# A change to a kernel

A Trainium2 kernel in raw Bass. Each change is traced through the code before it is run; then its result is given, and at the end why.

## The inputs

From the reference program:

~~~python
kernel_name = 'mk_gnn_preln_d2_gnn_r8_c0dd5c'
~~~

The reference program's inputs, by name, type and shape:

~~~text
x: float32 [12500, 96]
src: int32 [400000]
dst: int32 [400000]
edge_attr_32: float32 [400000, 32]
L0_gnn_W0: float32 [2, 96, 96]
L0_gnn_b0: float32 [2, 96]
L0_gnn_W1: float32 [2, 96, 96]
L0_gnn_b1: float32 [2, 96]
L0_gnn_W2: float32 [2, 192, 96]
L0_gnn_b2: float32 [2, 96]
L1_gnn_mW1: float32 [128, 96]
L1_gnn_mb1: float32 [96]
L1_gnn_mW2: float32 [96, 96]
L1_gnn_mb2: float32 [96]
L1_gnn_gW1: float32 [128, 96]
L1_gnn_gb1: float32 [96]
L1_gnn_gW2: float32 [96, 1]
L1_gnn_gb2: float32 [1]
L1_gnn_uW1: float32 [192, 96]
L1_gnn_ub1: float32 [96]
L1_gnn_uW2: float32 [96, 96]
L1_gnn_ub2: float32 [96]
L1_gnn_ln_g: float32 [96]
L1_gnn_ln_b: float32 [96]
~~~

## The kernel

This version passes the check below. Parts that the changes do not touch are left out, as marked.

~~~python
import concourse.bass as bass
from concourse import mybir
from contextlib import ExitStack
F32 = mybir.dt.float32
I32 = mybir.dt.int32
ALU = mybir.AluOpType
ACT = mybir.ActivationFunctionType
AX = mybir.AxisListType
N, E, D, ED = 12500, 400000, 96, 32
D1 = D + 1
P = 128
EPS = 1e-5
UNROLL = 5
TILES = 5
CE = TILES * P
CHUNKS = E // CE
BODIES = CHUNKS // UNROLL
WIN_BITS = 6
WIN = 1 << WIN_BITS
ROUNDS_MAX = (N - 1) // WIN + 1
NB = 100
BL = 5
GN = NB * BL
GROUPS = N // GN
GBODIES = GROUPS // UNROLL
assert CHUNKS * CE == E and BODIES * UNROLL == CHUNKS and GBODIES * UNROLL * GN == N
RING5, BACK5 = [0, 1, 2, 3, 4], [5, 5, 5, 5, 5]
RING2, BACK2 = [0, 1, 0, 1, 0], [1, 3, 2, 2, 2]
RING1, BACK1 = [0] * 5, [1] * 5
CREDIT = 5
def free_at(count, back):
    return count + (CREDIT + 1 - back)
def done_at(count):
    return count + (CREDIT + 1)
def skewed(eng, bodies, before, stages):
    most = max(skew for _, skew in stages)
    peeled = max(1, -(-most // UNROLL))
    def emit(first, k, skew, stage):
        back = -(-max(skew - k, 0) // UNROLL)
        body = first - back if back else first
        kk = k - skew + UNROLL * back
        total = body + before if before is not None else body
        stage(body * UNROLL + kk, kk, total * UNROLL + kk, total)
    for item in range(peeled * UNROLL):
        for stage, skew in stages:
            if item >= skew:
                emit(item // UNROLL, item % UNROLL, skew, stage)
    with eng.Fori(peeled, bodies) as b:
        for k in range(UNROLL):
            for stage, skew in stages:
                emit(b, k, skew, stage)
    for item in range(most):
        for stage, skew in stages:
            if item < skew:
                emit(bodies + item // UNROLL, item % UNROLL, skew, stage)
def gnn(nc, x, src, dst_tiles, dst_rows, edge_t, W0T, b0, W1T, b1, W2, b2, mW1, mb1, mW2T, mb2,
# ... lines 57 to 59 left out
    with ctx:
        def sb(name, shape, dt=F32):
            return ctx.enter_context(nc.sbuf_tensor(name, shape, dt))
        feat = sb("feat", [D1, N])
        sums = sb("sums", [P, N + WIN])
        dst_rel = sb("dst_rel", [P, CHUNKS * TILES])
        start0 = sb("start0", [1, CHUNKS])
        start_f = sb("start_f", [1, CHUNKS])
        start_i = sb("start_i", [1, CHUNKS], I32)
        rounds_i = sb("rounds_i", [P, 1], I32)
        rounds_w = sb("rounds_w", [P, 1])
        ident = sb("ident", [P, P])
        window = sb("window", [P, WIN])
        wa = sb("wa", [D1, 2, D])
        wb = sb("wb", [D1, 2, D])
        w_pre = sb("w_pre", [D1, 2 * D])
        w_edge = sb("w_edge", [ED, 2 * D])
        wu_self = sb("wu_self", [D1, D])
        wu_sum = sb("wu_sum", [D1, D])
        uw2 = sb("uw2", [D, D])
        ub2_col = sb("ub2_col", [D, 1])
        gw2_row = sb("gw2_row", [P, D])
        gb2_half = sb("gb2_half", [P, 1])
        lng_row = sb("lng_row", [NB, D])
        lnb_row = sb("lnb_row", [NB, D])
        eps_col = sb("eps_col", [NB, 1])
        idx = sb("idx", [P, 5, TILES], I32)
        got = sb("got", [P, 5, TILES * 2 * D])
        hot = sb("hot", [P, 5, TILES, WIN])
        msg = sb("msg", [P, 5, TILES, D1])
        edge_room = sb("edge_room", [P, 5, CE])
        edge = edge_room[0:ED, :, :]
        zz = sb("zz", [P, 5, TILES])
        gate = sb("gate", [P, 5, TILES])
        spare = edge_room[0:NB, :, 0:BL * D].rearrange("p k (b f) -> p k b f", f=D)
        xin = sb("xin", [NB, 5, BL, D])
        row = sb("row", [NB, 5, BL, D])
        def semaphores(own):
            used = []
            def name(n):
                used.append(nc.alloc_semaphore(name=n))
                return used[-1]
            def clear():
                nc.clear_and_free_semaphores(used)
                nc.all_engine_barrier()
            own.callback(clear)
            return (lambda *list_: [name(n) for n in list_]), (lambda n: [name(f"{n}{k}") for k in range(5)])
        passed = ctx.enter_context(nc.semaphore("passed"))
        def hold(eng):
            eng.sem_inc(passed, 1)
        def node_rows(table, g):
            return table[bass.ds(g * GN, GN), :].rearrange("(b p) f -> p b f", p=NB)
        def columns(t, rows, g):
            return t[0:rows, bass.ds(g * GN, GN)]
        def over(col, width=D):
            return col.unsqueeze(2).broadcast_to([NB, BL, width])
        def node_norm_first():
            with ExitStack() as own:
                names, slots = semaphores(own)
                def ps(name, shape):
                    return own.enter_context(nc.psum_tensor(name, shape, F32))
                def tmp(name, shape, dt=F32):
                    return own.enter_context(nc.sbuf_tensor(name, shape, dt))
                w0t = tmp("w0t", [D, 2, D1])
                w1t = tmp("w1t", [D, 2, D1])
                mw2t = tmp("mw2t", [D, D1])
                w2a = tmp("w2a", [D, 2, D])
                w2b = tmp("w2b", [D, 2, D])
                uw1b = tmp("uw1b", [D, D])
                b2r = tmp("b2r", [1, 2, D])
                last_row = tmp("last_row", [1, D1])
                lo = tmp("lo", [BODIES, UNROLL])
                hi = tmp("hi", [BODIES, UNROLL])
                starts = tmp("starts", [P, CHUNKS])
                window_i = tmp("window_i", [P, WIN], I32)
                widest = tmp("widest", [P, 4])
                widest_i = tmp("widest_i", [P, 2], I32)
                dst_i = got[:, :, :].rearrange("p a b -> p (a b)")[:, 0:CHUNKS * TILES].bitcast(I32)
                dst_c = sums[0:BODIES, 0:UNROLL * CE].bitcast(I32).rearrange("p (u e) -> p u e", u=UNROLL)
                his = hot[:, 0:2, :, :].rearrange("p a b c -> p (a b c)")[:, 0:CHUNKS]
                stat = tmp("n0_stat", [NB, 5, BL, 6])
                mean_var = tmp("n0_mv", [NB, 5, BL, 2])
                std = tmp("n0_std", [NB, 5, BL])
                shift = tmp("n0_shift", [NB, 5, BL])
# ... lines 144 to 152 stand in the diff
                     "stat_done", "var_done", "std_done", "rstd_done", "norm_done", "row_done",
                     "turned", "row_free", "feat_done")))
                loads = [(w_pre[0:D, 0:D], mW1[0:D, :]), (w_pre[0:D, D:2 * D], gW1[0:D, :]),
                         (w_pre[D:D1, 0:D], mb1), (w_pre[D:D1, D:2 * D], gb1),
                         (w_edge[:, 0:D], mW1[D:D + ED, :]), (w_edge[:, D:2 * D], gW1[D:D + ED, :]),
                         (wu_self[0:D, :], uW1[0:D, :]), (wu_self[D:D1, :], ub1),
                         (uw1b[:, :], uW1[D:2 * D, :]), (uw2[:, :], uW2), (ub2_col[:, :], ub2),
                         (gw2_row[:, :], gW2.partition_broadcast(P)),
                         (gb2_half[:, :], gb2.partition_broadcast(P)),
                         (lng_row[:, :], ln_g.partition_broadcast(NB)),
                         (lnb_row[:, :], ln_b.partition_broadcast(NB)),
                         (mw2t[:, 0:D], mW2T), (mw2t[:, D:D1], mb2)]
                for i in range(2):
                    loads += [(w0t[:, i, 0:D], W0T[i]), (w0t[:, i, D:D1], b0[i]),
                              (w1t[:, i, 0:D], W1T[i]), (w1t[:, i, D:D1], b1[i]),
                              (w2a[:, i, :], W2[i, 0:D, :]), (w2b[:, i, :], W2[i, D:2 * D, :]),
                              (b2r[:, i, :], b2[i])]
                block = own.enter_context(nc.Block())
                @block.sync
                def _(sp):
                    sp.sem_inc(row_free, CREDIT)
                    def load(g, k, count, body):
                        sp.wait_ge(row_done, free_at(count, BACK5[k]))
                        sp.dma_start(xin[:, k, :, :], node_rows(x, g)).then_inc(x_ready[k], 16)
                    def store(g, k, count, body):
                        sp.wait_ge(row_done, done_at(count))
                        sp.dma_start(node_rows(rows_h, g), row[:, k, :, :]).then_inc(row_stored[k], 16)
                    def stored(g, k, count, body):
                        sp.wait_ge(row_stored[k], 16 * (body + 1))
                        sp.sem_inc(row_free, 1)
                    skewed(sp, GBODIES, None, [(load, 0), (store, 3), (stored, 4)])
                @block.gpsimd
                def _(pool):
                    pool.memset(ident[:, :], 0.0).then_inc(sel_set, 1)
                    pool.wait_ge(sel_set, 1)
                    pool.affine_select(out=ident[:, :], in_=ident[:, :], compare_op=ALU.not_equal,
                                       fill=1.0, base=0, pattern=[[-1, P]], channel_multiplier=1)\
                        .then_inc(sel_set, 1)
                    pool.iota(window_i[:, :], pattern=[[1, WIN]], base=0, channel_multiplier=0)\
# ... lines 192 to 197 stand in the diff
                    pool.wait_ge(ext_out, 32)
                    flat = extents.rearrange("a b u -> a (b u)")
# ... lines 200 to 215 stand in the diff
                        for b in range(BL):
                            dve.bn_stats(stat[:, k, b, :], xin[:, k, b, :]).then_inc(stat_done, 1)
                        dve.wait_ge(stat_done, count * BL + BL)
                        hold(dve)
                        for b in range(BL):
                            i = dve.bn_aggr(mean_var[:, k, b, :], stat[:, k, b, :])
                        i.then_inc(var_done, 1)
                    def shifts(g, k, count, body):
                        dve.wait_ge(std_done, done_at(count))
                        dve.reciprocal(std[:, k, :], std[:, k, :]).then_inc(rstd_done, 1)
                        dve.wait_ge(rstd_done, count + 1)
                        dve.wait_ge(row_done, free_at(count, BACK5[k]))
# ... lines 228 to 239 stand in the diff
                    dve.tensor_copy(start_f[:, :], starts[0:1, :]).then_inc(wide, 1)
                    dve.tensor_copy(start_i[:, :], starts[0:1, :]).then_inc(wide, 1)
                    dve.wait_ge(wide, 4)
                    dve.tensor_reduce(widest[:, 0:1], his, AX.X, ALU.max).then_inc(wide, 1)
                    dve.wait_ge(wide, 5)
                    dve.tensor_copy(widest_i[:, 0:1], widest[:, 0:1]).then_inc(wide, 1)
                    dve.wait_ge(wide, 6)
                    dve.tensor_scalar(widest_i[:, 1:2], widest_i[:, 0:1], WIN_BITS, None,
                                      ALU.arith_shift_right).then_inc(wide, 1)
                    dve.wait_ge(wide, 7)
                    dve.tensor_scalar(widest[:, 1:2], widest_i[:, 1:2], 1.0, None, ALU.add).then_inc(wide, 1)
                    dve.wait_ge(wide, 8)
                    dve.tensor_copy(rounds_i[:, :], widest[:, 1:2]).then_inc(wide, 1)
                    dve.tensor_scalar(rounds_w[:, :], widest[:, 1:2], float(WIN), None, ALU.mult)\
                        .then_inc(wide, 1)
                    dve.wait_ge(wide, 10)
                    dve.wait_ge(tiles_in, 16)
                    dve.tensor_tensor(dst_rel[:, :].rearrange("p (c t) -> p c t", t=TILES),
                                      dst_i.rearrange("p (c t) -> p c t", t=TILES),
                                      starts[:, :].unsqueeze(2).broadcast_to([P, CHUNKS, TILES]),
                                      ALU.subtract).then_inc(rel_done, 1)
                    dve.wait_ge(rel_done, 1)
                @block.scalar
                def _(act):
                    for to, of in loads:
# ... lines 265 to 272 stand in the diff
                        act.activation(std[:, k, :], mean_var[:, k, :, 1], ACT.Sqrt,
                                       bias=eps_col[:, :]).then_inc(std_done, 1)
                    def relu(g, k, count, body):
                        act.wait_ge(norm_done, done_at(count))
                        act.wait_ge(row_free, free_at(count, BACK5[k]))
                        for b in range(BL):
# ... lines 279 to 289 stand in the diff
                    for n, to in enumerate((wa[:, 0, :], wa[:, 1, :], wb[:, 0, :], wb[:, 1, :], wu_sum[:, :])):
                        act.activation(to, p_w[:, n, 0:D], ACT.Copy).then_inc(w_out, 1)
                    act.wait_ge(w_out, 5)
                    act.wait_ge(halved, 1)
                @block.tensor
                def _(pe):
                    pe.wait_ge(sel_set, 2)
                    def turn(g, k, count, body):
                        pe.wait_ge(row_done, done_at(count))
                        pe.wait_ge(feat_done, free_at(count, BACK2[k]))
                        for b in range(BL):
                            i = pe.transpose(p_t[:, RING2[k], b * NB:(b + 1) * NB], row[:, k, b, :],
                                             ident[0:NB, 0:NB])
# ... lines 303 to 309 stand in the diff
                        pe.matmul(p_w[:, 2 + i, 0:D], w0t[:, i, :], w2b[:, i, :], start=True, stop=True)
                    pe.matmul(p_w[:, 4, 0:D], mw2t[:, :], uw1b[:, :], start=True, stop=True).then_inc(w_mul, 1)
        def load_indices(sp, name, idx_ready, gathered, more=None):
            rounds = sp.value_load(rounds_i[0:1, 0:1], min_val=1, max_val=ROUNDS_MAX)
            for k in range(UNROLL):
                sp.dma_start(idx[:, k, :], src[k]).then_inc(idx_ready[k], 16)
                if more:
                    more(k, k, None)
            with sp.Fori(0, rounds) as r:
                with sp.Fori(1, BODIES) as b:
                    for k in range(UNROLL):
                        sp.wait_ge(gathered[k], (r * BODIES + b) * (16 * TILES))
                        sp.dma_start(idx[:, k, :], src[bass.ds(b * UNROLL + k, 1)].rearrange(
                            "c p t -> (c p) t")).then_inc(idx_ready[k], 16)
                        if more:
                            more(b * UNROLL + k, k, (r * BODIES + b) * UNROLL + k)
                for k in range(UNROLL):
                    sp.wait_ge(gathered[k], (r * BODIES + BODIES) * (16 * TILES))
                    sp.dma_start(idx[:, k, :], src[k]).then_inc(idx_ready[k], 16)
                    if more:
                        more(k, k, (r * BODIES + BODIES) * UNROLL + k)
            for k in range(UNROLL):
                sp.wait_ge(idx_ready[k], rounds * (16 * BODIES) + 16)
                hold(sp)
        def gather_rows(pool, table, width, pitch, idx_ready, gathered, free):
            rounds = pool.value_load(rounds_i[0:1, 0:1], min_val=1, max_val=ROUNDS_MAX)
            with pool.Fori(0, rounds) as r:
                with pool.Fori(0, BODIES) as b:
                    for k in range(UNROLL):
                        body = r * BODIES + b
                        pool.wait_ge(idx_ready[k], body * 16 + 16)
                        hold(pool)
                        pool.wait_ge(free, body * UNROLL + (k + 1))
                        hold(pool)
                        for t in range(TILES):
                            pool.indirect_dma_start(
                                got[:, k, t * pitch:t * pitch + width], None, table,
                                bass.IndirectOffsetOnAxis(idx[:, k, t:t + 1], axis=0))\
                                .then_inc(gathered[k], 16)
        def one_hot(dve, chunk, k):
            rel = dst_rel[:, bass.ds(chunk * TILES, TILES)].unsqueeze(2).broadcast_to([P, TILES, WIN])
            cols = window[:, :].unsqueeze(1).broadcast_to([P, TILES, WIN])
            return dve.tensor_tensor(hot[:, k, :, :], rel, cols, ALU.is_equal)
        def add_window(dve, chunk, p_seg_slot, start_reg):
            dve.reg_load(start_reg, start_i[0:1, bass.ds(chunk, 1)])
            start = dve.snap(start_reg, min_val=0, max_val=N)
            where = sums[0:D1, bass.ds(start, WIN)]
            return dve.tensor_tensor(where, where, p_seg_slot, ALU.add)
        def move_windows(dve, moved, r):
            dve.tensor_scalar(dst_rel[:, :], dst_rel[:, :], float(-WIN), None, ALU.add).then_inc(moved, 1)
            dve.tensor_scalar(start_f[:, :], start_f[:, :], float(WIN), None, ALU.add).then_inc(moved, 1)
            dve.wait_ge(moved, r * 3 + 2)
            dve.tensor_scalar(start_i[:, :], start_f[:, :], float(N), None, ALU.min).then_inc(moved, 1)
            dve.wait_ge(moved, r * 3 + 3)
            hold(dve)
        def restore_windows(dve, back):
            dve.tensor_scalar(dst_rel[:, :], dst_rel[:, :], rounds_w[:, 0:1], None, ALU.add).then_inc(back, 1)
            dve.tensor_copy(start_f[:, :], start0[:, :]).then_inc(back, 1)
            dve.tensor_copy(start_i[:, :], start0[:, :]).then_inc(back, 1)
            dve.wait_ge(back, 3)
        def linear_pass(name, table):
            with ExitStack() as own:
                names, slots = semaphores(own)
                p_seg = own.enter_context(nc.psum_tensor(name + "_seg", [D1, 5, 512], F32))
                idx_ready, gathered = slots(name + "_idx_ready"), slots(name + "_gathered")
                hot_done, seg_done, added, zeroed, moved, back = names(
                    name + "_hot_done", name + "_seg_done", name + "_added", name + "_zeroed",
                    name + "_moved", name + "_back")
                block = own.enter_context(nc.Block())
                def rows_of(k):
                    return got[:, k, 0:TILES * D1].rearrange("p (t f) -> p t f", f=D1)
                @block.sync
                def _(sp):
                    load_indices(sp, name, idx_ready, gathered)
                @block.gpsimd
                def _(pool):
                    gather_rows(pool, table, D, D1, idx_ready, gathered, seg_done)
                @block.tensor
                def _(pe):
                    pe.sem_inc(seg_done, CREDIT)
# ... lines 390 to 392 left out
                    with pe.Fori(0, rounds) as r:
# ... lines 394 to 401 left out
                        skewed(pe, BODIES, r * BODIES, [(segment, 0)])
                @block.vector
                def _(dve):
                    dve.sem_inc(added, CREDIT)
                    rounds = dve.value_load(rounds_i[0:1, 0:1], min_val=1, max_val=ROUNDS_MAX)
                    start_reg = dve.alloc_register(name + "_start")
                    for k in range(5):
                        i = dve.memset(rows_of(k)[:, :, D:D1], 1.0)
# ... lines 410 to 413 left out
                    with dve.Fori(0, rounds) as r:
# ... lines 415 to 422 left out
                        skewed(dve, BODIES, r * BODIES, [(hots, 0), (add, 1)])
                        move_windows(dve, moved, r)
                    restore_windows(dve, back)
                    dve.wait_ge(added, rounds * CHUNKS + CREDIT)
                    hold(dve)
        def gated_pass(name, table):
            with ExitStack() as own:
                names, slots = semaphores(own)
                p_edge = own.enter_context(nc.psum_tensor(name + "_edge", [P, 2, 3, 512], F32))
                p_seg = own.enter_context(nc.psum_tensor(name + "_seg", [D1, 2, 512], F32))
# ... lines 433 to 461 left out
                def _(pe):
                    pe.sem_inc(seg_done, CREDIT)
                    rounds = pe.value_load(rounds_i[0:1, 0:1], min_val=1, max_val=ROUNDS_MAX)
                    with pe.Fori(0, rounds) as r:
                        def edges(chunk, k, count, body):
                            pe.wait_ge(edge_ready[k], body * 16 + 16)
                            pe.wait_ge(pre_done, free_at(count, BACK2[k]))
                            for t in range(TILES):
                                i = pe.matmul(p_edge[:, RING2[k], t // 2, t % 2 * 2 * D:(t % 2 + 1) * 2 * D],
# ... lines 471 to 473 left out
                        def segment(chunk, k, count, body):
# ... lines 475 to 477 left out
                            for t in range(TILES):
                                i = pe.matmul(p_seg[:, RING2[k], 0:WIN], msg[:, k, t, :], hot[:, k, t, :],
                                              start=t == 0, stop=t == TILES - 1)
                            i.then_inc(seg_done, 1)
                        skewed(pe, BODIES, r * BODIES, [(edges, 0), (segment, 3)])
                @block.scalar
                def _(act):
                    rounds = act.value_load(rounds_i[0:1, 0:1], min_val=1, max_val=ROUNDS_MAX)
                    with act.Fori(0, rounds) as r:
# ... lines 487 to 497 left out
                        skewed(act, BODIES, r * BODIES, [(gelus, 0), (tanh, 1)])
                @block.vector
                def _(dve):
                    dve.sem_inc(pre_done, CREDIT)
                    dve.sem_inc(z_done, CREDIT)
                    dve.sem_inc(added, CREDIT)
# ... lines 504 to 508 left out
                    with dve.Fori(0, rounds) as r:
                        def pre(chunk, k, count, body):
# ... lines 511 to 513 left out
                            dve.tensor_tensor(four, four, p_edge[:, RING2[k], 0:2, 0:4 * D], ALU.add)
                            one = got[:, k, 8 * D:10 * D]
                            dve.tensor_tensor(one, one, p_edge[:, RING2[k], 2, 0:2 * D], ALU.add)\
# ... lines 517 to 537 left out
                        def add(chunk, k, count, body):
# ... lines 539 to 541 left out
                            add_window(dve, chunk, p_seg[:, RING2[k], 0:WIN], start_reg).then_inc(added, 1)
                        skewed(dve, BODIES, r * BODIES,
# ... lines 544 to 546 left out
                    dve.wait_ge(added, rounds * CHUNKS + CREDIT)
                    hold(dve)
        def node_layer(name, layer, last):
            with ExitStack() as own:
# ... lines 551 to 558 left out
                y_t = tmp("y_t", [D, 2, GN])
                turned_s = tmp("turned_s", [D1, 2, GN])
                ring_p, back_p = (RING1, BACK1) if last else (RING2, BACK2)
# ... lines 562 to 573 left out
                (proj_done, y_t_done, y_done, stat_done, var_done, std_done, rstd_done, row_done,
                 row_free, turned, feat_done) = names(
                    *(name + n for n in ("proj_done", "y_t_done", "y_done", "stat_done", "var_done",
                                         "std_done", "rstd_done", "row_done", "row_free", "turned",
                                         "feat_done")))
# ... lines 579 to 588 left out
                def _(sp):
                    sp.sem_inc(row_free, CREDIT)
                    sp.sem_inc(mid_free, CREDIT)
# ... lines 592 to 597 left out
                    def mid_is_stored(g, k, count, body):
                        sp.wait_ge(mid_stored[k], body * 16 + 16)
                        sp.sem_inc(mid_free, 1)
# ... lines 601 to 606 left out
                    def row_is_stored(g, k, count, body):
                        sp.wait_ge(row_stored[k], body * 16 + 16)
                        sp.sem_inc(row_free, 1)
                    if last:
                        skewed(sp, GBODIES, None, [(load, 0), (row_is_stored, 7), (mid_is_stored, 3),
                                                   (store_mid, 2), (store_pre, 6)])
                    else:
                        skewed(sp, GBODIES, None, [(store_x1, 0), (row_is_stored, 1)])
                @block.tensor
                def _(pe):
                    pe.sem_inc(y_done, CREDIT)
                    pe.sem_inc(turned, CREDIT)
                    pe.sem_inc(pre_done, CREDIT)
                    def project(g, k, count, body):
                        pe.wait_ge(y_t_done, free_at(count, back_p[k]))
                        to = p_proj[:, ring_p[k], 0:GN]
                        pe.matmul(to, wa[:, layer, :], columns(feat, D1, g), start=True, stop=False)
                        pe.matmul(to, wb[:, layer, :], columns(sums, D1, g), start=False, stop=True)\
                            .then_inc(proj_done, 1)
                    def to_rows(g, k, count, body):
                        pe.wait_ge(y_t_done, done_at(count))
                        pe.wait_ge(y_used, free_at(count, BACK2[k]))
                        for b in range(BL):
                            i = pe.transpose(p_y[:, RING2[k], b * D:(b + 1) * D],
                                             y_t[:, RING2[k], b * NB:(b + 1) * NB], ident[0:D, 0:D])
                        i.then_inc(y_done, 1)
                    def turn(g, k, count, body):
                        pe.wait_ge(row_done, done_at(count))
                        pe.wait_ge(feat_done, free_at(count, BACK2[k]))
                        for b in range(BL):
                            i = pe.transpose(p_turn[:, RING2[k], b * NB:(b + 1) * NB], row[:, k, b, :],
                                             ident[0:NB, 0:NB])
                        i.then_inc(turned, 1)
                    def table(g, k, count, body):
                        pe.wait_ge(turned_kept, count + 1)
                        pe.wait_ge(pre_kept, free_at(count, 1))
                        for b in range(BL):
                            i = pe.matmul(p_pre[:, b // 2, b % 2 * 2 * D:(b % 2 + 1) * 2 * D],
                                          turned_s[:, RING2[k], b * NB:(b + 1) * NB], w_pre[:, :],
                                          start=True, stop=True)
                        i.then_inc(pre_done, 1)
                    if last:
                        pe.wait_ge(ones_set, 1)
                        hold(pe)
                        skewed(pe, GBODIES, None, [(to_rows, 1), (project, 0), (turn, 3), (table, 4)])
                    else:
                        skewed(pe, GBODIES, None, [(project, 0), (to_rows, 1), (turn, 2)])
                @block.scalar
                def _(act):
                    act.sem_inc(y_t_done, CREDIT)
                    act.sem_inc(std_done, CREDIT)
                    act.sem_inc(std2_done, CREDIT)
                    act.sem_inc(feat_done, CREDIT)
                    act.sem_inc(pre_kept, CREDIT)
                    if last:
                        act.sem_inc(row_done, CREDIT)
                    def copy_y(g, k, count, body):
                        act.wait_ge(proj_done, count + 1)
                        act.wait_ge(y_done, free_at(count, BACK2[k]))
                        act.activation(y_t[:, RING2[k], :], p_proj[:, ring_p[k], 0:GN], ACT.Copy)\
                            .then_inc(y_t_done, 1)
                    def root(g, k, count, body):
# ... lines 669 to 677 left out
                    def relu(g, k, count, body):
                        act.wait_ge(norm_done, done_at(count))
                        act.wait_ge(turned, free_at(count, BACK5[k]))
# ... lines 681 to 684 left out
                    def keep(g, k, count, body):
                        act.wait_ge(turned, done_at(count))
                        if last:
                            act.wait_ge(pre_done, free_at(count, BACK2[k]))
                            act.activation(turned_s[0:D, RING2[k], :], p_turn[:, RING2[k], 0:GN],
                                           ACT.Copy).then_inc(turned_kept, 1)
                        act.activation(columns(feat, D, g), p_turn[:, RING2[k], 0:GN], ACT.Copy)\
                            .then_inc(feat_done, 1)
                    def keep_pre(g, k, count, body):
# ... lines 694 to 696 left out
                        act.activation(four, p_pre[:, 0:2, 0:4 * D], ACT.Copy)
                        act.activation(got[0:NB, k, 8 * D:10 * D], p_pre[:, 2, 0:2 * D], ACT.Copy)\
                            .then_inc(pre_kept, 1)
                    if last:
                        skewed(act, GBODIES, None, [(root2, 2), (relu, 3), (root, 1), (keep, 4),
                                                    (keep_pre, 5), (copy_y, 0)])
                    else:
                        skewed(act, GBODIES, None, [(copy_y, 0), (root, 1), (keep, 2)])
                @block.vector
                def _(dve):
                    if last:
                        dve.sem_inc(mid_done, CREDIT)
                        dve.sem_inc(norm_done, CREDIT)
                        dve.memset(turned_s[D:D1, :, :], 1.0).then_inc(ones_set, 1)
                    else:
                        dve.sem_inc(row_done, CREDIT)
                    def statistics(g, k, count, body):
                        dve.wait_ge(y_done, done_at(count))
                        dve.wait_ge(std_done, free_at(count, BACK5[k]))
                        for b in range(BL):
                            dve.bn_stats(stat[:, k, b, :], p_y[:, RING2[k], b * D:(b + 1) * D])\
# ... lines 718 to 723 left out
                    def y_rows(k):
                        return p_y[:, RING2[k], 0:BL * D].rearrange("p (b f) -> p b f", f=D)
                    def scale(g, k, count, body):
# ... lines 727 to 729 left out
                        dve.wait_ge(turned, free_at(count, BACK5[k]))
# ... lines 731 to 763 left out
                    if last:
                        skewed(dve, GBODIES, None, [(normalise, 2), (residual, 1), (statistics, 0)])
                    else:
                        skewed(dve, GBODIES, None, [(scale, 1), (statistics, 0)])
        def node_update():
            with ExitStack() as own:
# ... lines 770 to 774 left out
                hidden = tmp("hidden", [D, 2, GN])
                upd = tmp("upd", [D, 2, GN])
# ... lines 777 to 791 left out
                def _(pool):
# ... lines 793 to 797 left out
                    skewed(pool, GBODIES, None, [(base, 0)])
                @block.sync
                def _(sp):
                    sp.sem_inc(out_free, CREDIT)
# ... lines 802 to 807 left out
                    def stored(g, k, count, body):
                        sp.wait_ge(out_stored[k], body * 16 + 16)
                        sp.sem_inc(out_free, 1)
                    skewed(sp, GBODIES, None, [(load, 0), (store, 3), (stored, 4)])
                @block.tensor
                def _(pe):
                    pe.sem_inc(down_done, CREDIT)
                    pe.sem_inc(y_done, CREDIT)
                    def up(g, k, count, body):
                        pe.wait_ge(gelu_done, free_at(count, BACK2[k]))
                        to = p_hidden[:, RING2[k], 0:GN]
                        pe.matmul(to, wu_self[:, :], columns(feat, D1, g), start=True, stop=False)
                        pe.matmul(to, wu_sum[:, :], columns(sums, D1, g), start=False, stop=True)\
                            .then_inc(up_done, 1)
                    def down(g, k, count, body):
                        pe.wait_ge(gelu_done, done_at(count))
                        pe.wait_ge(upd_done, free_at(count, BACK2[k]))
                        to = p_upd[:, RING2[k], 0:GN]
                        pe.matmul(to, uw2[:, :], hidden[:, RING2[k], :], start=True, stop=False)
                        pe.matmul(to, ident[0:D, 0:D], columns(feat, D, g), start=False, stop=True)\
                            .then_inc(down_done, 1)
                    def to_rows(g, k, count, body):
                        pe.wait_ge(upd_done, done_at(count))
                        pe.wait_ge(cent_done, free_at(count, BACK2[k]))
                        for b in range(BL):
                            i = pe.transpose(p_y[:, RING2[k], b * D:(b + 1) * D],
                                             upd[:, RING2[k], b * NB:(b + 1) * NB], ident[0:D, 0:D])
                        i.then_inc(y_done, 1)
                    skewed(pe, GBODIES, None, [(up, 0), (down, 1), (to_rows, 2)])
                @block.scalar
                def _(act):
                    act.sem_inc(gelu_done, CREDIT)
                    act.sem_inc(upd_done, CREDIT)
                    act.sem_inc(std_done, CREDIT)
                    def gelu(g, k, count, body):
                        act.wait_ge(up_done, count + 1)
                        act.wait_ge(down_done, free_at(count, BACK2[k]))
                        act.activation(hidden[:, RING2[k], :], p_hidden[:, RING2[k], 0:GN], ACT.Gelu)\
                            .then_inc(gelu_done, 1)
                    def copy_upd(g, k, count, body):
                        act.wait_ge(down_done, done_at(count))
                        act.wait_ge(y_done, free_at(count, BACK2[k]))
                        act.activation(upd[:, RING2[k], :], p_upd[:, RING2[k], 0:GN], ACT.Identity,
                                       bias=ub2_col[:, :]).then_inc(upd_done, 1)
                    def root(g, k, count, body):
# ... lines 853 to 856 left out
                    skewed(act, GBODIES, None, [(gelu, 0), (copy_upd, 1), (root, 3)])
                @block.vector
                def _(dve):
                    dve.sem_inc(cent_done, CREDIT)
                    dve.sem_inc(out_done, CREDIT)
                    def centre(g, k, count, body):
                        dve.wait_ge(y_done, done_at(count))
                        dve.wait_ge(std_done, free_at(count, BACK5[k]))
                        for b in range(BL):
                            dve.bn_stats(stat[:, k, b, :], p_y[:, RING2[k], b * D:(b + 1) * D])\
# ... lines 867 to 874 left out
                        for b in range(BL):
                            i = dve.scalar_tensor_tensor(
                                out=cent[:, k, b, :], in0=p_y[:, RING2[k], b * D:(b + 1) * D],
# ... lines 878 to 893 left out
                    skewed(dve, GBODIES, None, [(centre, 0), (finish, 2)])
# ... lines 895 to 936 left out
~~~

## The check

Each version is built for the chip and then run in the instruction-level simulator with its race detector on. The run must end, and the outputs must be finite and agree with the reference within bounds. A version can fail by a data race, a semaphore race, a deadlock, NaN or inf, wrong values, a read of memory that it has not written, or a refusal by the build. The simulator fills memory that was never written with NaN and refuses most reads of bytes that still belong to an earlier tile.

## Change 1, to the kernel above

~~~diff
--- before.py
+++ after.py
@@ -144,9 +144,10 @@
                 p_w = ps("p_w", [D1, 5, 512])
                 p_t = ps("n0_pt", [D, 2, 512])
                 (w_in, halved, w_mul, w_out, dst_in, tiles_in, iota_done, sel_set, ext_out, ext_in,
-                 min_done, wide, rel_done, consts) = names(
+                 min_done, wide, rel_done, consts, ones_done) = names(
                     "w_in", "halved", "w_mul", "w_out", "dst_in", "tiles_in", "iota_done", "sel_set",
-                    "ext_out", "ext_in", "min_done", "wide", "rel_done", "consts")
+                    "ext_out", "ext_in", "min_done", "wide", "rel_done", "consts",
+                    "ones_done")
                 x_ready, row_stored = slots("n0_x_ready"), slots("n0_stored")
                 (stat_done, var_done, std_done, rstd_done, norm_done, row_done, turned, row_free,
                  feat_done) = names(*("n0_" + n for n in (
@@ -192,6 +193,8 @@
                         .then_inc(iota_done, 1)
                     pool.dma_start(dst_c, dst_rows).then_inc(dst_in, 16)
                     pool.dma_start(dst_i, dst_tiles).then_inc(tiles_in, 16)
+                    pool.wait_ge(iota_done, 1)
+                    pool.memset(feat[D:D1, :], 1.0).then_inc(ones_done, 1)
                     pool.wait_ge(min_done, 2)
                     pool.dma_start(extents[0], lo[:, :]).then_inc(ext_out, 16)
                     pool.dma_start(extents[1], hi[:, :]).then_inc(ext_out, 16)
@@ -200,16 +203,22 @@
                     pool.dma_start(starts[:, :], flat[0:1, :].partition_broadcast(P)).then_inc(ext_in, 16)
                     pool.dma_start(his, flat[1:2, :].partition_broadcast(P)).then_inc(ext_in, 16)
                     pool.wait_ge(ext_in, 32)
-                    pool.wait_ge(tiles_in, 16)
+                    pool.wait_ge(ones_done, 1)
                 @block.vector
                 def _(dve):
                     dve.memset(last_row[:, :], 0.0).then_inc(consts, 1)
-                    dve.memset(feat[D:D1, :], 1.0).then_inc(consts, 1)
                     dve.memset(msg[:, :, :, D:D1], 1.0).then_inc(consts, 1)
                     dve.memset(eps_col[:, :], EPS).then_inc(consts, 1)
-                    dve.wait_ge(consts, 4)
+                    dve.wait_ge(consts, 3)
                     dve.memset(last_row[:, D:D1], 1.0).then_inc(consts, 1)
+                    dve.wait_ge(iota_done, 1)
+                    dve.tensor_copy(window[:, :], window_i[:, :]).then_inc(iota_done, 1)
+                    dve.wait_ge(iota_done, 2)
+                    dve.wait_ge(dst_in, 16)
+                    dve.tensor_reduce(lo[:, :], dst_c, AX.X, ALU.min).then_inc(min_done, 1)
+                    dve.tensor_reduce(hi[:, :], dst_c, AX.X, ALU.max).then_inc(min_done, 1)
                     dve.sem_inc(norm_done, CREDIT)
+                    dve.sem_inc(feat_done, CREDIT)
                     def statistics(g, k, count, body):
                         dve.wait_ge(x_ready[k], 16 * (body + 1))
                         dve.wait_ge(std_done, free_at(count, BACK5[k]))
@@ -228,12 +237,11 @@
                         dve.scalar_tensor_tensor(out=shift[:, k, :], in0=mean_var[:, k, :, 0],
                                                  scalar=-1.0, in1=std[:, k, :], op0=ALU.mult,
                                                  op1=ALU.mult).then_inc(norm_done, 1)
-                    skewed(dve, GBODIES, None, [(statistics, 0), (shifts, 1)])
-                    dve.wait_ge(iota_done, 1)
-                    dve.tensor_copy(window[:, :], window_i[:, :]).then_inc(iota_done, 1)
-                    dve.wait_ge(dst_in, 16)
-                    dve.tensor_reduce(lo[:, :], dst_c, AX.X, ALU.min).then_inc(min_done, 1)
-                    dve.tensor_reduce(hi[:, :], dst_c, AX.X, ALU.max).then_inc(min_done, 1)
+                    def keep(g, k, count, body):
+                        dve.wait_ge(turned, count + 1)
+                        dve.tensor_copy(columns(feat, D, g), p_t[:, RING2[k], 0:GN])\
+                            .then_inc(feat_done, 1)
+                    skewed(dve, GBODIES, None, [(statistics, 0), (shifts, 1), (keep, 3)])
                     dve.wait_ge(ext_in, 32)
                     dve.tensor_tensor(his, his, starts[:, :], ALU.subtract).then_inc(wide, 1)
                     dve.tensor_copy(start0[:, :], starts[0:1, :]).then_inc(wide, 1)
@@ -265,8 +273,7 @@
                         act.dma_start(to, of).then_inc(w_in, 16)
                     act.sem_inc(std_done, CREDIT)
                     act.sem_inc(row_done, CREDIT)
-                    act.sem_inc(feat_done, CREDIT)
-                    act.wait_ge(consts, 5)
+                    act.wait_ge(consts, 4)
                     def root(g, k, count, body):
                         act.wait_ge(var_done, count + 1)
                         act.wait_ge(norm_done, free_at(count, BACK5[k]))
@@ -279,11 +286,7 @@
                             i = act.activation(row[:, k, b, :], xin[:, k, b, :], ACT.Relu,
                                                scale=std[:, k, b:b + 1], bias=shift[:, k, b:b + 1])
                         i.then_inc(row_done, 1)
-                    def keep(g, k, count, body):
-                        act.wait_ge(turned, count + 1)
-                        act.activation(columns(feat, D, g), p_t[:, RING2[k], 0:GN], ACT.Copy)\
-                            .then_inc(feat_done, 1)
-                    skewed(act, GBODIES, None, [(root, 0), (relu, 1), (keep, 2)])
+                    skewed(act, GBODIES, None, [(root, 0), (relu, 1)])
                     act.wait_ge(w_in, 16 * len(loads))
                     act.mul(gb2_half[:, :], gb2_half[:, :], 0.5).then_inc(halved, 1)
                     act.wait_ge(w_mul, 1)
@@ -303,7 +306,7 @@
                         i.then_inc(turned, 1)
                     skewed(pe, GBODIES, None, [(turn, 0)])
                     pe.wait_ge(w_in, 16 * len(loads))
-                    pe.wait_ge(consts, 5)
+                    pe.wait_ge(consts, 4)
                     for i in range(2):
                         pe.matmul(p_w[:, i, 0:D], w1t[:, i, :], w2a[:, i, :], start=True, stop=False)
                         pe.matmul(p_w[:, i, 0:D], last_row[:, :], b2r[:, i, :], start=False, stop=True)
~~~

### Trace

1. Hunks in diff order.
 - Names: one new semaphore `ones_done`.
 - Pool: after the `dst_c`/`dst_i` loads, a wait on `iota_done` and a memset of `feat[D:D1, :]` (partition 96, 12500 fp32) that increments `ones_done`. The closing wait changes from `tiles_in` to `ones_done`.
 - Vector prologue: the feat memset goes and `consts` drops from 5 to 4. The `window` copy and the `lo`/`hi` reductions move ahead of the norm loop, with a new wait `iota_done >= 2`. `feat_done` credit is added.
 - Vector loop: `keep` (reads `p_t`, writes `feat`) is added at skew 3, and the old tail lines are removed.
 - Scalar: the `feat_done` credit and `keep` are removed, and `consts` becomes 4.
 - Tensor: `consts` becomes 4.

2. `consts`. The vector engine now issues memsets of `last_row`, `msg` and `eps_col` (3 increments), waits for 3, then memsets `last_row[:, D:D1]` for a total of 4. Scalar waits 4 before `Sqrt` reads `eps_col`. Tensor waits 4 before reading `last_row`. No 5 remains in the printed lines. The overlapping `last_row` writes stay ordered by the wait for 3. Closed.

3. `iota_done`. The iota raises it to 1. The vector copy waits for 1 and raises it to 2. Can the pool's new wait for 1 be met by the wrong increment? The copy's increment cannot exist before the iota's, so value 1 always implies the iota. The vector wait for 2 needs both. Nothing on pool before the `dst_in` and `tiles_in` issues waits on vector, so moving the vector wait for `dst_in` ahead of the loop closes no cycle.

4. Early reductions. `dve.wait_ge(dst_in, 16)` precedes both reads of `dst_c`, which lies in `sums[0:125, 0:3200]`. CHUNKS is 625 and BODIES 125, so `lo` is [125, 5]. Pool waits `min_done >= 2` before storing `lo` and `hi`, then `ext_out` 32, then loads `starts` and `his`. These loads can now run during the norm loop. `his` lies in `hot` and `starts` is its own tensor; the loop touches `xin`, `row`, `stat`, `mean_var`, `std`, `shift`, `p_t`, `feat`, `eps_col` and `ident`. No overlap. Vector still waits `ext_in` 32 before reading them, and the `wide` counts 4 to 10 are unchanged.

5. Removed `pool.wait_ge(tiles_in, 16)`. The reader of `dst_i` is the vector subtraction, which keeps `dve.wait_ge(tiles_in, 16)`. So the load's completion is still seen within the block by an engine that ends in `rel_done`. Closed.

6. Pool memset of `feat`. It is an SBUF write, which pool may do; the Trainium skill's GPSIMD page lists memset among its operations and forbids only PSUM. Start partition 96 is the start of core 6's range. Vector `keep` writes `feat[0:96]`, partitions 0 to 95, so the two are disjoint. No printed line of this block reads the ones row. Pool ends on `ones_done`, so the memset has finished before pool leaves the block. The shared port costs time only.

7. Vector `keep` operands. `p_t[:, RING2[k], 0:GN]` is 96 partitions by 500 fp32, inside one 512-column bank, and vector may read PSUM. The destination is `columns(feat, D, g)` with a loop-derived offset; `one_hot` already uses such an offset on vector. For g = 24 the columns are 12000 to 12499, inside N = 12500. In the loop, skew 3 gives k = 0: back 1, kk = 2 of the prior body; k = 3: kk = 0 of the current one. The tail emits items 22, 23 and 24. All 25 are covered.

8. PSUM slots. Tensor waits `feat_done >= count + 6 - back`. With credit 5, item 5 (back 1) needs 10, so keeps 0..4 are done; slot 0 was last used by item 4. Item 6 (back 3) needs 9, so keeps 0..3; slot 1 was last used by item 3. Item 7 (back 2) needs keeps 0..5, and slot 0's last user is 5. A bank is therefore not rewritten during vector's read. The credit now comes from vector before any copy, so counts are unchanged.

9. Does vector deadlock? At item i it runs `statistics(i)`, `shifts(i-1)`, `keep(i-3)`.
 - `statistics(i)` needs `load(i)`, which needs `relu(i-5)`; the prior SP trip also needs `relu(i-4)`, whose `shifts` ran at vector item i-3.
 - `keep(i-3)` needs `turn(i-3)`, which needs `relu(i-3)`, whose `shifts` ran at item i-2, and keeps no later than i-4.
 - `relu(i-3)` sits in scalar trip i-2 behind `root(i-2)`, which needs `statistics(i-2)`, already issued. It also needs `row_free` from `stored(i-8)`, long reachable.
 First trip: at item 3, `keep(0)` waits `turned` 1, with `shifts(0)` done at item 1. Middle: item 8, `keep(5)` needs `relu(5)`, which needs `stored(0)` from SP trip 4. Last: `keep(24)` needs `turn(24)`, which needs `keep(22)`, emitted two tail trips earlier. No cycle.

10. Waits lost with scalar `keep`. Its `act.wait_ge(turned, count + 1)` had ordered scalar behind tensor's reads of `row`. `relu(j)` rewrites `row[:, k]`, read by `turn(j-5)`. The printed `relu` waits only `norm_done` and `row_free`; `row_free` covers the store, not the transpose. Is `relu(5)` free to overrun `turn(0)`? It needs `norm_done >= 11`, that is `shifts(5)`, issued in vector item 6. Vector item 5 ended with `keep(2)`, after `dve.wait_ge(turned, 3)`. So `turn(0)`, and even `turn(2)`, is complete. In general `shifts(j)` follows `keep(j-3)`, while only j-5 is needed. The last trip is the same: `shifts(24)` in tail item 0 follows `keep(21)`, and needs 19. The order survives through `norm_done`.

11. The other slots scalar reuses. `root(j)` writes `std[:, k]`, which `relu(j-5)` read as scale. `root(j)` waits `var_done >= j+1`; `statistics(j)` waits `x_ready`; `load(j)` waits `row_done` for `relu(j-5)`. `shifts(j)` waits `row_done` `free_at` before rewriting `shift`. `xin` reuse is guarded by the same load wait. Closed without the removed stage.

12. End of block. The last two `feat_done` increments have no waiter on tensor (item 24 needs only keeps 0..22). Vector, however, issues the whole `wide` chain and the subtraction afterwards and waits `rel_done >= 1`. The PSUM page of the Trainium skill states VectorE's queue is strict FIFO, and that last instruction's increment stands behind the copies. Later readers of `feat` are in other blocks.

13. Weighing. The riskiest access is scalar's rewrite of `row` against `turn`, since the direct wait left with `keep`; it closes through `dve.wait_ge(turned, count + 1)` in vector `keep` ahead of the `norm_done` increment `relu` waits for. The moved ones row, bank reuse and counts all close. The forecast is a pass.

Verdict before the run: it passes the check (chance of passing: 88 in 100).

### Result

The version passed the check.

## Why change 1 passed

A near version failed with a data race:

~~~text
RaceCondition: Serialization hazard (Pool instruction with Q7 core 6 writing SBUF partitions 96-111 then Pool instruction with Q7 core 0 writing SBUF partitions 96-111): the earlier instruction is Pool instruction #8 and engine Pool is only synchronized with Pool instructions through #5 when the current instruction issues; two Q7 cores both reading, or both writing, the same 16 SBUF partitions at the same time can corrupt data and hang the Pool engine (seen on trn2 hardware). Make the Pool engine wait for the earlier instruction's completion before it issues the current one.
Earlier instruction:
[cut]
~~~

From that version to this one:

~~~diff
--- before.py
+++ after.py
@@ -194,4 +194,5 @@
                     pool.dma_start(dst_c, dst_rows).then_inc(dst_in, 16)
                     pool.dma_start(dst_i, dst_tiles).then_inc(tiles_in, 16)
+                    pool.wait_ge(iota_done, 1)
                     pool.memset(feat[D:D1, :], 1.0).then_inc(ones_done, 1)
                     pool.wait_ge(min_done, 2)
~~~

The place most likely to break was the ones row moved to Pool: `pool.memset(feat[D:D1, :], 1.0)`. It starts at partition 96, and its Q7 cores are counted from there, so core 0 writes in partitions 96-111. The Pool iota into `window_i`, a [128, 64] tile starting at partition 0, has core 6 on those same partitions. Consecutive Pool instructions are no barrier between cores, so core 0 could begin the memset while core 6 still wrote.

`pool.wait_ge(iota_done, 1)` keeps this right. Only the iota can supply the first increment, because the vector copy that adds the second waits for 1.

The near version lacks exactly that line. Its message reports core 6 and then core 0 writing partitions 96-111, with Pool synchronized only through #5 while the earlier instruction is #8. The message does not name #8. It is likely the iota; the `pool.affine_select` before it also writes 128 partitions and was not waited for, and the wait on the later iota removes the error in either case. In the kernel before the change the row was `dve.memset(feat[D:D1, :], 1.0)`, so no such Pool pair existed.

The deciding rule, cores counted from the operand's start and no two cores both reading, or both writing, the same 16 partitions at a time, comes from the message; that Pool order is no barrier comes from the Trainium skill's GPSIMD page.

On a chip. No chip run of this version is shown, and a pass in the simulator leaves that open.

The trace in hindsight. The outcome was reached without the main risk. Step 6 is false in "Start partition 96 is the start of core 6's range": for this operand core 0 writes partition 96, as the message says. It therefore never asked whether an earlier Pool write by another core was complete. Step 3 tested only which increment meets the new wait, not what the wait protects. Step 13 named the `row` rewrite as riskiest; its closure holds on recount: `relu(5)` needs `norm_done` 11, hence `shifts(5)`, issued after `keep(2)` waited for `turned` 3. The pass agrees with steps 8 to 10 on bank reuse, the deadlock question and the lost `turned` wait. No step rested on left-out lines.

To carry over. When a Pool instruction on a tile starting at a nonzero partition is added after other Pool writes, count its Q7 cores from that start and check for a completion wait on earlier Pool writes that other cores made to the same physical partitions, even in a different tensor.
